# A change to a kernel

A Trainium2 kernel in Tile for eight cores. Each change is traced through the code before it is run; then its result is given, and at the end why.

## The inputs

From the reference program:

~~~python
kernel_name = 'mk_conv_preact_d2_conv_nchw512_9f81dd'
~~~

The reference program's inputs, by name, type and shape, before any split over the cores:

~~~text
x: bfloat16 [8, 512, 64, 64]
L0_conv_Wq: bfloat16 [512, 512]
L0_conv_bq: bfloat16 [512]
L0_conv_Wk: bfloat16 [512, 512]
L0_conv_bk: bfloat16 [512]
L0_conv_Wv: bfloat16 [512, 512]
L0_conv_bv: bfloat16 [512]
L1_conv_norm_g: bfloat16 [512]
L1_conv_norm_b: bfloat16 [512]
L1_conv_in_proj_w: bfloat16 [512, 128]
L1_conv_conv_w: bfloat16 [256, 4]
L1_conv_conv_b: bfloat16 [256]
L1_conv_x_proj_w: bfloat16 [40, 256]
L1_conv_dt_proj_w: bfloat16 [256, 8]
L1_conv_dt_proj_b: bfloat16 [256]
L1_conv_A_log: bfloat16 [256, 16]
L1_conv_D_param: bfloat16 [256]
L1_conv_out_proj_w: bfloat16 [128, 256]
L1_conv_proj_w: bfloat16 [512, 512]
L1_conv_proj_b: bfloat16 [512]
L1_conv_skip_scale: bfloat16 [1]
~~~

## The kernel

This version passes the check below. Parts that the changes do not touch are left out, as marked.

~~~python
from contextlib import ExitStack
import concourse.bass as bass
import concourse.tile as tile
from concourse import mybir
from concourse.libnrt import PhysicalAddress, get_dma_mask_from_physical
from concourse.replica_groups import logical_to_physical_core_id
F = mybir.ActivationFunctionType
ALU = mybir.AluOpType
AX = mybir.AxisListType
f32 = mybir.dt.float32
bf = mybir.dt.bfloat16
ET = mybir.EngineType
N_CORES = 8
C = 512
NC4 = 4
L = 4096
TM = 1024
NBLK = L // TM
STEPS = []
for _b in range(NBLK):
    for _c in range(NC4):
        if (_b, _c) in ((0, 0), (NBLK - 1, NC4 - 1)):
# ... lines 23 to 25 left out
NK = len(STEPS)
FIN = [(b, 0, TM) for b in range(NBLK - 1)] + [(NBLK - 1, 0, 512), (NBLK - 1, 512, 512)]
NFIN = len(FIN)
DH = 2
S = 16
CS = [2, 4, 6, 12]
NCS = len(CS)
GROUPS = [list(range(N_CORES))]
def input_shard_spec():
    return {"x": (("core_a", "core_b", "hbm"), None, None, None)}
def kernel(tc: tile.TileContext, ins: dict, outs: list) -> None:
    nc = tc.nc
    out = outs[0]
    with ExitStack() as ctx:
        ctx.enter_context(nc.allow_low_precision(reason="bf16 operands, fp32 accumulation"))
        ctx.enter_context(nc.allow_non_contiguous_dma(reason="small parameter columns"))
        _body(nc, tc, ins, out, ctx)
def _body(nc, tc, ins, out, ctx):
    const = ctx.enter_context(tc.tile_pool(name="const", bufs=1))
    dram = ctx.enter_context(tc.tile_pool(name="dram", bufs=1, space=bass.MemoryType.DRAM))
    psm = ctx.enter_context(tc.tile_pool(name="psm", bufs=2, space=bass.MemoryType.PSUM))
    every = [
        dram.tile([N_CORES, 128, NC4 * FIN[b][2]], bf, name=f"every{b}", tag=f"every{b}") for b in range(NFIN)
# ... lines 49 to 53 left out
    def P1(shape, dt, name):
        return const.tile(shape, dt, name=name, tag=name)
    def misc():
        return psm.tile([128, 512], f32, name="m", tag="m")
    pro = ctx.enter_context(ExitStack())
    prs = pro.enter_context(tc.tile_pool(name="pro", bufs=1))
    prp = pro.enter_context(tc.tile_pool(name="prp", bufs=1, space=bass.MemoryType.PSUM))
    def Q(shape, dt, name):
        return prs.tile(shape, dt, name=name, tag=name)
# ... lines 63 to 84 left out
    ident = P1([128, 128], bf, "ident")
# ... lines 86 to 107 left out
    def col(name, n, src):
        raw = P1([128, n], bf, name + "_r")
        nc.sync.dma_start(out=raw[:], in_=src.rearrange("(n p) -> p n", p=128))
        o = P1([128, n], f32, name)
        return o, raw
# ... lines 113 to 123 left out
    skip_r = P1([128, 1], bf, "skip_r")
    nc.sync.dma_start(out=skip_r[:], in_=ins["L1_conv_skip_scale"].rearrange("(a b) -> a b", b=1).broadcast_to([128, 1]))
    g_row = Q([128, 512], bf, "g_row")
    nc.sync.dma_start(out=g_row[:], in_=ins["L1_conv_norm_g"].rearrange("(a b) -> a b", a=1).broadcast_to([128, 512]))
    b_row = Q([128, 512], bf, "b_row")
    nc.sync.dma_start(out=b_row[:], in_=ins["L1_conv_norm_b"].rearrange("(a b) -> a b", a=1).broadcast_to([128, 512]))
    nc.sync.dma_start(out=pw[:], in_=ins["L1_conv_proj_w"].rearrange("(n p) k -> p n k", p=128))
    nc.sync.dma_start(out=x0[:], in_=xin[:, :, 0:512])
    dgb = []
    for i in range(2):
        d = dram.tile([4, 128, 128 * S], bf, name=f"dgb{i}", tag=f"dgb{i}")
        for tt in range(4):
            nc.sync.dma_start(
                out=d[tt].rearrange("p (a f) -> p a f", a=2), in_=ztile[:].unsqueeze(1).broadcast_to([128, 2, 1024])
            )
        dgb.append(d)
    norm_g, norm_b, conv_b, dt_b, dparam, proj_b, bv16 = (
        cols[k_][0] for k_ in ("norm_g", "norm_b", "conv_b", "dt_b", "dparam", "proj_b", "bv16")
# ... lines 142 to 152 left out
    w_o = P1([128, 2, 128], bf, "w_o")
    w_p = P1([128, 4, 512], bf, "w_p")
    bias_o = P1([128, 4], f32, "bias_o")
    o_bf = P1([128, 4, 256], bf, "o_bf")
    r2 = P1([128, 4], f32, "r2")
    q2 = P1([128, 4], f32, "q2")
    nc.gpsimd.tensor_scalar(bv16[:], cols["bv16"][1][:], 16.0, None, ALU.mult)
    for nm in ("norm_g", "norm_b", "conv_b", "dt_b", "dparam", "proj_b"):
        nc.gpsimd.tensor_copy(cols[nm][0][:], cols[nm][1][:])
    nc.gpsimd.tensor_copy(conv_w[:], conv_wr[:])
    nc.gpsimd.tensor_copy(skip_f[:], skip_r[:])
    wc = Q([128, 4, 2, 128], bf, "wc")
    for k in range(4):
        for h in range(2):
            nc.gpsimd.tensor_scalar(wc[:, k, h], ipw[:, h], conv_w[:, h, k : k + 1], None, ALU.mult)
    nc.gpsimd.tensor_scalar(skI[:], ident[:], skip_f[:, 0:1], None, ALU.mult)
    for h in range(2):
        nc.gpsimd.tensor_scalar(dI[:, h], ident[:], dparam[:, h : h + 1], None, ALU.mult)
    pg = Q([128, 4, 512], bf, "pg")
    jb = Q([128, 4, 512], bf, "jb")
    rs = Q([128, 4], f32, "rs")
    bo = Q([128, 4], f32, "bo")
    def wtp(dst, src, rows, eng):
        ps = prp.tile([128, 1024], bf, name="wt", tag="wt", bufs=2)
        w = src[0].shape[0]
        for i, s_ in enumerate(src):
            nc.tensor.transpose(ps[:rows, i * w : (i + 1) * w], s_, ident[:w, :w])
        p = ps[:rows, : len(src) * w]
        if eng == "a":
            nc.scalar.copy(dst, p)
        else:
            nc.vector.tensor_copy(dst, p)
# ... lines 185 to 187 left out
    xavp = [prp.tile([128, 2, 256], f32, name=f"xav{i}", tag=f"xav{i}", bufs=1) for i in range(2)]
    xsp = prp.tile([128, 2, 256], f32, name="xsp", tag="xsp", bufs=1)
    def xav_mm(c):
        v = x_sb[:, c].rearrange("p (a i w j) -> p a i w j", a=16, i=4, w=16)
        o = xavp[c // 2][:, c % 2].rearrange("p (a w) -> p a w", w=16)
        for i in range(4):
            for j in range(4):
                nc.tensor.matmul(o, ident[:], v[:, :, i, :, j], start=(i == 0 and j == 0), stop=(i == 3 and j == 3))
    def xs_mm(c):
        v = x_sb[:, c].rearrange("p (n k) -> p n k", k=16)
        for k in range(16):
            nc.tensor.matmul(xsp[:, c - 2], ident[:], v[:, :, k], start=(k == 0), stop=(k == 15))
    st3 = Q([128, 2], f32, "st3")
    HL = L // 2
# ... lines 202 to 219 left out
    def group_norm_coeffs(stats, r, q, nm):
        ps = misc()
        nc.tensor.matmul(ps[:, 0:8], grp[:], stats[:].rearrange("p c k -> p (c k)"), start=True, stop=True)
        mv = Q([128, 4, 2], f32, "mv" + nm)
        nc.vector.tensor_copy(mv[:].rearrange("p c k -> p (c k)"), ps[:, 0:8])
        va = Q([128, 4], f32, "va" + nm)
        nc.vector.tensor_tensor(va[:], mv[:, :, 0], mv[:, :, 0], ALU.mult)
        nc.vector.tensor_tensor(va[:], mv[:, :, 1], va[:], ALU.subtract)
        nc.vector.tensor_scalar(va[:], va[:], 0.0, 1e-5, ALU.max, ALU.add)
        nc.scalar.activation(r[:], va[:], F.Abs_reciprocal_sqrt)
        nc.vector.scalar_tensor_tensor(q[:], mv[:, :, 0], -1.0, r[:], ALU.mult, ALU.mult)
# ... lines 231 to 237 left out
    G = Q([128, 4, 512], bf, "G")
    for ci in range(4):
        ps = misc()
        for oi in range(4):
            nc.tensor.matmul(ps[:], wq[:, oi, ci * 128 : (ci + 1) * 128], wk[:, oi], start=(oi == 0), stop=(oi == 3))
        nc.scalar.copy(G[:, ci], ps[:])
    wkb = Q([128, 4], f32, "wkb")
    ps = misc()
    for ci in range(4):
        for oi in range(4):
# ... lines 248 to 253 left out
    RT = Q([128, 4, 256], bf, "RT")
    for ci in range(4):
        ps = misc()
        for cj in range(4):
            nc.tensor.matmul(ps[:, :256], G[:, cj, ci * 128 : (ci + 1) * 128], xa[:, cj], start=(cj == 0), stop=(cj == 3))
# ... lines 259 to 266 left out
    V = Q([128, 2, 512], bf, "V")
    AT = Q([128, 2, 256], bf, "AT")
# ... lines 269 to 272 left out
    for n in range(2):
        ps = misc()
        for ci in range(4):
            nc.tensor.matmul(ps[:, :256], RT[:, ci, n * 128 : (n + 1) * 128], xa[:, ci], start=(ci == 0), stop=(ci == 3))
        scp.append(ps)
    for n in range(2):
        mx = Q([128, 1], f32, f"mx{n}")
# ... lines 280 to 283 left out
        nc.scalar.activation(e[:], scp[n][:, :256], F.Exp, bias=mx[:, 0:1], scale=isq, accum_out=sm[:, 0:1])
        es.append(e)
        sms.append(sm)
    for n in range(2):
        nc.vector.reciprocal(sms[n][:], sms[n][:])
# ... lines 289 to 292 left out
    nc.scalar.activation(A_neg[:], alog[:], F.Exp)
    nc.gpsimd.tensor_scalar(A_neg[:], A_neg[:], -1.0, None, ALU.mult)
    nc.scalar.activation(dummy[:], dummy[:], F.Abs_reciprocal_sqrt)
    for m in range(2):
        ps = prp.tile([128, 512], f32, name="wt", tag="wt", bufs=2)
# ... lines 298 to 311 left out
    for h in range(2):
        ps = prp.tile([128, 1024], bf, name="wt", tag="wt", bufs=2)
        nc.tensor.transpose(ps[:, :40], xpw[:, h * 128 : (h + 1) * 128], ident[:40, :40])
        nc.vector.tensor_copy(w_xpA[:, h, 0:8], ps[:, 0:8])
        nc.vector.tensor_copy(w_xpB[:, h, 0:S], ps[:, 8:24])
# ... lines 317 to 324 left out
    for co in range(4):
        ps = misc()
        for m in range(2):
            nc.tensor.matmul(ps[:, :256], V[:, m, co * 128 : (co + 1) * 128], AT[:, m], start=(m == 0), stop=(m == 1))
        nc.scalar.activation(o_bf[:, co], ps[:, :256], F.Identity, bias=bv16[:, co : co + 1], accum_out=so[:, co : co + 1])
        nc.vector.scalar_tensor_tensor(w1[:, co], o_bf[:, co], 16.0, xs2[:, co], ALU.mult, ALU.add)
        nc.vector.scalar_tensor_tensor(w1[:, co], w1[:, co], 1.0, o_bf[:, co], ALU.mult, ALU.mult, accum_out=so2[:, co : co + 1])
    nc.vector.scalar_tensor_tensor(st2[:, :, 0], so[:], 16.0, st[:, :, 0], ALU.mult, ALU.add)
    nc.vector.tensor_tensor(st2[:, :, 1], st[:, :, 1], so2[:], ALU.add)
    group_norm_coeffs(st2, r2, q2, "2")
    for j in range(4):
        wtp(w_p[:, j], [pg[:, i, j * 128 : (j + 1) * 128] for i in range(4)], 128, "v")
    pro.close()
    _main(nc, tc, ctx, out, dict(locals()))
class _Act:
    FREE = (F.Identity, F.Copy, F.Square)
    def __init__(self, nc):
        self.nc, self.t, self.table = nc, 0.0, None
    def cost(self, out, func):
        n = 1
        for s_ in out.shape[1:]:
            n *= s_
        c = 0.19 + n * 0.00084
        if func not in self.FREE and func != self.table:
            c += 1.28
        return c
    def activation(self, out, in_, func, **kw):
        self.t += self.cost(out, func)
        if func not in self.FREE:
            self.table = func
        return self.nc.scalar.activation(out, in_, func, **kw)
    def copy(self, out, in_):
        self.t += self.cost(out, F.Copy)
        return self.nc.scalar.copy(out, in_)
def _main(nc, tc, ctx, out, g):
    sc = _Act(nc)
    x0, xin, ident, ones_c, dummy = g["x0"], g["xin"], g["ident"], g["ones_c"], g["dummy"]
    norm_g, norm_b, conv_b, dt_b = g["norm_g"], g["norm_b"], g["conv_b"], g["dt_b"]
    A_neg, skI, dI = g["A_neg"], g["skI"], g["dI"]
    w_xi, w_z, w_xpA, w_xpB, w_dt, w_o, w_p = (g[k] for k in ("w_xi", "w_z", "w_xpA", "w_xpB", "w_dt", "w_o", "w_p"))
    bias_o, o_bf, r2, q2, psm, const = (g[k] for k in ("bias_o", "o_bf", "r2", "q2", "psm", "const"))
    every, cc, pid, dgb = g["every"], g["cc"], g["pid"], g["dgb"]
    UN = DH * S
    NU = NK * UN
    DA_BUFS = 7
    Y_LAG = 4
    CB_AHEAD = 3
    work = ctx.enter_context(tc.tile_pool(name="work", bufs=2))
    psu = ctx.enter_context(tc.tile_pool(name="psu", bufs=2, space=bass.MemoryType.PSUM))
    psy = ctx.enter_context(tc.tile_pool(name="psy", bufs=1, space=bass.MemoryType.PSUM))
    drs = ctx.enter_context(tc.tile_pool(name="drs", bufs=2, space=bass.MemoryType.DRAM))
    def misc():
        return psm.tile([128, 512], f32, name="m", tag="m")
    def miscb():
        return psm.tile([128, 1024], bf, name="mb", tag="m")
    def W(shape, dt, tag, bufs=2):
        return work.tile(shape, dt, name=tag, tag=tag, bufs=bufs)
    negI = const.tile([128, 128], bf, name="negI", tag="negI")
    nc.gpsimd.tensor_scalar(negI[:], ident[:], -1.0, None, ALU.mult)
    hstate = const.tile([128, NC4 * UN], bf, name="hstate", tag="hstate")
    dga, dgc = [], []
    zbox = W([128, 8, 64, NCS], bf, "dgC")
    ztile = zbox[:].rearrange("p t i s -> p (t i s)")[:, :TM]
    nc.gpsimd.memset(ztile, 0.0)
    for i in range(2):
        dga.append(g["dram"].tile([8, 128, 64 * S], bf, name=f"dga{i}", tag=f"dga{i}"))
        dgc.append(g["dram"].tile([8, 128, 64 * NCS], bf, name=f"dgc{i}", tag=f"dgc{i}"))
    def dga_zero(i, q):
        nc.sync.dma_start(
            out=dga[i][2 * q : 2 * q + 2].rearrange("t p f -> p t f"), in_=ztile.unsqueeze(1).broadcast_to([128, 2, TM])
        )
    def dgc_zero(i, q):
        nc.sync.dma_start(
            out=dgc[i][4 * q : 4 * q + 4].rearrange("t p f -> p t f"),
            in_=ztile[:, : 64 * NCS].unsqueeze(1).broadcast_to([128, 4, 64 * NCS]),
        )
    HS = [slice(j * 512, (j + 1) * 512) for j in range(2)]
    hooks = {}
    def at(n, f, *a):
        hooks.setdefault(n, []).append((f, a))
    def run_now(seq):
        for _, f, a in sorted(seq, key=lambda e: e[0]):
            f(*a)
    xn_t, st, ymt = {}, {}, {}
    soft = set()
    def stats_tasks(src, off, TL, need_mu, base, t_sq, add, first=False, b=None):
        nj = TL // 512
        b = {} if b is None else b
        HS = [slice(off + j * 512, off + (j + 1) * 512) for j in range(nj)]
        def sq(j):
            s = W([128, NC4, 512], bf, "t4", 1)
            if first:
                for c in range(NC4):
                    nc.vector.tensor_tensor(s[:, c], src()[:, c, HS[j]], src()[:, c, HS[j]], ALU.mult)
            else:
                sc.activation(s[:], src()[:, :, HS[j]], F.Square)
            b["sq"] = s
        def pm(j):
            p = misc()
            for c in range(NC4):
                nc.tensor.matmul(p[:], ones_c[:], src()[:, c, HS[j]], start=(c == 0), stop=(c == 3))
            b["pm"] = p
        def m2(j):
            if "va" not in b:
                b["va"] = W([128, TM], f32, "va", 1)
                b["rstd"] = W([128, TM], bf, "rstd", 1)
                if need_mu:
                    b["mu"] = W([128, TM], bf, "mu", 1)
            sc.activation(b["va"][:, HS[j]], b["pm"][:], F.Square)
            if need_mu:
                sc.copy(b["mu"][:, HS[j]], b["pm"][:])
        def pq(j):
            p = misc()
            for c in range(NC4):
                nc.tensor.matmul(p[:], ones_c[:], b["sq"][:, c], start=(c == 0), stop=(c == 3))
            b["pq"] = p
        def va(j):
            v = b["va"][:, HS[j]]
            nc.vector.tensor_tensor(v, b["pq"][:], v, ALU.subtract)
            if j == nj - 1:
                v = b["va"][:, off : off + TL]
                nc.vector.tensor_scalar(v, v, 0.0, 1e-5, ALU.max, ALU.add)
        def rsq():
            sc.activation(b["rstd"][:, off : off + TL], b["va"][:, off : off + TL], F.Abs_reciprocal_sqrt)
            if first == 2:
                sc.activation(dummy[:], dummy[:], F.Silu)
        for j in range(nj):
            t = base[j] if isinstance(base, tuple) else base + 2 * j
            add(t, sq, j)
            add(t, pm, j)
            add(t + 1, m2, j)
            add(t + 1, pq, j)
            add(t + 2 + (nj > 1), va, j)
        add(max(t_sq, t + 3), rsq)
        return b
    def ln_in_tasks(blk, off, TL, box, t_h, t_st, t_sq, t_nm, add, first=0, add_rest=None, rest=None, spread=False):
        t0 = TM * blk + off
        nj = TL // 512
        xs = slice(off, off + TL)
        HS = [slice(off + j * 512, off + (j + 1) * 512) for j in range(nj)]
        def xload():
            box["x", off] = W([128, NC4, TL], bf, "xr", 1)
            nc.sync.dma_start(out=box["x", off][:], in_=xin[:, :, t0 : t0 + TL])
# ... lines 468 to 471 left out
        def hp(c, j):
            if "hb" not in box:
                box["hb"] = W([128, NC4, TM], bf, "hb", 1)
            ps = misc()
            a = t0 + j * 512
            nc.tensor.matmul(ps[:], ident[:], box["x", off][:, c, j * 512 : j * 512 + 512], start=True, stop=False)
            ob = o_bf[:, c, a // 16 : a // 16 + 32].unsqueeze(2).broadcast_to([128, 32, 16])
            nc.tensor.matmul(ps[:].rearrange("p (a b) -> p a b", b=16), ident[:], ob, start=False, stop=True)
            box[c, j] = ps
        def ha(c, j):
            sc.activation(box["hb"][:, c, HS[j]], box.pop((c, j))[:], F.Identity, bias=q2[:, c : c + 1], scale=r2[:, c : c + 1])
        for c in range(NC4):
            for j in range(nj):
                t = t_h + ((8, 17, 9, 18, 12, 24, 13, 25)[c * nj + j] if spread else c)
                add(t, hp, c, j)
            for j in range(nj):
                t = t_h + ((8, 17, 9, 18, 12, 24, 13, 25)[c * nj + j] if spread else c)
                add(t + 1, ha, c, j)
        b = stats_tasks(lambda: box["hb"], off, TL, True, t_st, t_sq, add, first, b=box)
        def norm(c):
            if off == 0:
                xn = xn_t[blk, c] = W([128, 3 + TM], bf, "xn", 6)
                if blk == 0:
                    nc.vector.memset(xn[:, 0:3], 0.0)
                else:
                    nc.vector.tensor_copy(xn[:, 0:3], xn_t[blk - 1, c][:, TM : TM + 3])
            d = box["hb"][:, c, xs]
            if spread and c == 0:
                nc.vector.tensor_tensor(b["mu"][:, xs], b["mu"][:, xs], b["rstd"][:, xs], ALU.mult)
            if not spread:
                nc.vector.tensor_tensor(d, d, b["mu"][:, xs], ALU.subtract)
            nc.vector.tensor_tensor(d, d, b["rstd"][:, xs], ALU.mult)
        def xnp(c, j):
            ps = box["n", c, j] = misc()
            nc.tensor.matmul(ps[:], ident[:], box["hb"][:, c, HS[j]], start=True, stop=False)
            nc.tensor.matmul(ps[:], negI[:], b["mu"][:, HS[j]], start=False, stop=True)
        def xnq(c, j):
            o = 3 + off + j * 512
            sc.activation(
                xn_t[blk, c][:, o : o + 512], box.pop(("n", c, j))[:], F.Identity,
                bias=norm_b[:, c : c + 1], scale=norm_g[:, c : c + 1],
            )
        def xna(c):
            sc.activation(
                xn_t[blk, c][:, 3 + off : 3 + off + TL], box["hb"][:, c, xs], F.Identity,
                bias=norm_b[:, c : c + 1], scale=norm_g[:, c : c + 1],
            )
        for c in range(NC4):
            ad, t = (add, t_nm) if c == 0 or add_rest is None else (add_rest, 0)
            dl = rest[c] if rest and c else (0, 10, 25, 33)[c] if spread else c
            ad(t + dl, norm, c)
            if spread:
                for j in range(nj):
                    ad(t + dl + 1, xnp, c, j)
                    ad(t + dl + 2, xnq, c, j)
            else:
                ad(t + dl + 1, xna, c)
    def stage_a_tasks(k, w, add):
        blk, c, off, TL = STEPS[k]
        cur = STEPS[k - 1][3] if k else 512
        nj = TL // 512
        wide = TL == 512
        NT = 4 if wide else 8
# ... lines 535 to 538 left out
        def alloc():
            d["xc"] = W([128, DH, TL], bf, "xc")
            d["zs"] = W([128, DH, TL], bf, "zs")
            d["dt"] = W([128, DH, TL], bf, "dt")
            d["dtxT"] = W([128, NT, 256], bf, "dtxT")
            d["diag"] = W([128, NT, 128 if wide else 64, S], bf, "diag")
            if not wide:
                d["dgC"] = W([128, NT, 64, NCS], bf, "dgC")
            d["cd"] = drs.tile([S, TL], bf, name="cd", tag="cd", bufs=2)
            d["xn"] = xn_t[blk, c]
        def s1p(h, j, z):
            ps = misc()
            xn = d["xn"]
            if z:
                nc.tensor.matmul(ps[:], w_z[:, h], xn[:, off + 3 + j * 512 : off + 515 + j * 512], start=True, stop=True)
            else:
                for tap in range(4):
                    nc.tensor.matmul(ps[:], w_xi[:, tap, h], xn[:, off + tap + j * 512 : off + tap + j * 512 + 512], start=(tap == 0), stop=(tap == 3))
            ps_[h, j, z] = ps
        def s1a(h, j, z):
            ps = ps_.pop((h, j, z))
            if z:
                sc.activation(d["zs"][:, h, HS[j]], ps[:], F.Silu)
            else:
                sc.activation(d["xc"][:, h, HS[j]], ps[:], F.Silu, bias=conv_b[:, h : h + 1])
        order = [(h, j, zz) for j in range(nj) for h in range(DH) for zz in range(2)]
        if k == 0:
            order = [(h, 0, zz) for zz in range(2) for h in range(DH)]
# ... lines 567 to 583 left out
        def rp(j):
            if j == 0:
                d["rows"] = W([24, TL], bf, "rows", 1)
            ps = misc()
            for h in range(DH):
                nc.tensor.matmul(ps[:24], w_xpA[:, h], d["xc"][:, h, HS[j]], start=(h == 0), stop=(h == 1))
            ps_["r", j] = ps
        def ra(j):
            sc.copy(d["rows"][:, HS[j]], ps_.pop(("r", j))[:24])
        def cdd():
            nc.sync.dma_start(out=d["cd"][:], in_=d["rows"][8:24])
        def bp():
            ps = misc()
            SW = S if wide else S + NCS
            for tt in range(NT):
                for q in range(1 if wide else 2):
                    if wide:
                        sl, o = slice(tt * 128, tt * 128 + 128), ps[:, tt * SW : (tt + 1) * SW]
                    else:
                        sl, o = slice(q * 512 + tt * 64, q * 512 + tt * 64 + 64), ps[q * 64 : q * 64 + 64, tt * SW : (tt + 1) * SW]
                    for h in range(DH):
                        nc.tensor.matmul(o, d["xc"][:, h, sl], w_xpB[:, h, 0:SW], start=(h == 0), stop=(h == 1))
            ps_["b"] = ps
        def ba():
            SW = S if wide else S + NCS
            d["bT"] = W([128, NT, SW], bf, "bT", 1)
            sc.copy(d["bT"][:].rearrange("p t s -> p (t s)"), ps_.pop("b")[:, : NT * SW])
        def dgw():
            P = 128 if wide else 64
            for q in range(128 // P):
                v = dg[:, q * P : (q + 1) * P, 0:S]
                ap = [list(a) for a in v.ap]
                dst = bass.AP(v.tensor, v.offset, [[P * S + S, P], ap[0], [1, S]])
                nc.sync.dma_start(out=dst, in_=d["bT"][q * P : (q + 1) * P, :, 0:S])
                if not wide:
                    v = dgc[k % 2][:, q * P : (q + 1) * P, 0:NCS]
                    ap = [list(a) for a in v.ap]
                    dst = bass.AP(v.tensor, v.offset, [[P * NCS + NCS, P], ap[0], [1, NCS]])
                    nc.sync.dma_start(out=dst, in_=d["bT"][q * P : (q + 1) * P, :, S:])
        def dgcr():
            nc.sync.dma_start(
                out=d["dgC"][:].rearrange("p t i s -> p t (i s)"), in_=dgc[k % 2][:].rearrange("t p f -> p t f")
            )
        def dgr(tt):
            nc.sync.dma_start(out=d["diag"][:, tt], in_=dg[tt].rearrange("p (i s) -> p i s", s=S))
        def dgx(tt, eng):
            eng.tensor_tensor(
                d["diag"][:, tt], ident[:].unsqueeze(2).broadcast_to([128, 128, S]),
                d["bT"][:, tt].unsqueeze(1).broadcast_to([128, 128, S]), ALU.mult,
            )
        w2 = w + nw + 1
        if k == 0:
# ... lines 636 to 641 left out
            add(w2 + 0.6, dgw)
            add(w2 + 2.1, dgx, 2, nc.gpsimd)
            add(w2 + 2.1, dgx, 0, nc.vector)
            add(w2 + 2.2, dgr, 3)
        else:
            for j in range(nj):
                add(w2, rp, j)
                add(w2 + 1, ra, j)
# ... lines 650 to 657 left out
        def dp(h, j):
            ps = misc()
            nc.tensor.matmul(ps[:], w_dt[:, h * 128 : (h + 1) * 128], d["rows"][0:8, HS[j]], start=True, stop=True)
            ps_["d", h, j] = ps
        def da(h, j):
            sc.activation(d["dt"][:, h, HS[j]], ps_.pop(("d", h, j))[:], F.Softplus, bias=dt_b[:, h : h + 1])
        w3 = w2 + (3 if cur == 512 else 5)
        if k == 0:
            add(w3 + 2, lambda: sc.activation(dummy[:], dummy[:], F.Exp))
            add(w3 + 5.1, dgx, 1, nc.vector)
        od = [(h, j) for h in range(DH) for j in range(nj)]
        add(w3, dp, *od[0])
        add(w3, dp, *od[1])
# ... lines 671 to 674 left out
        for o in od[2:]:
            add(w3 + 2, da, *o)
        pe_ = nc.gpsimd if cur == 1024 else nc.vector
        def dx():
            d["dtx"] = W([128, DH, TL], bf, "t4", 1)
            for h in range(DH):
                pe_.tensor_tensor(d["dtx"][:, h], d["dt"][:, h], d["xc"][:, h], ALU.mult)
        def a0c():
            d["dt0"] = W([128, DH], f32, "dt0", 2)
            nc.gpsimd.tensor_copy(d["dt0"][:], d["dt"][:, :, 0])
        def a0e():
            d["a0"] = W([128, DH, S], f32, "a0", 2)
            for h in range(DH):
                sc.activation(d["a0"][:, h], A_neg[:, h], F.Exp, scale=d["dt0"][:, h : h + 1])
        def a0m(h):
            d["c0", h] = W([128, S], bf, f"c0{h}", 2)
            nc.gpsimd.tensor_tensor(
                d["c0", h][:], d["a0"][:, h], hstate[:, c * UN + h * S : c * UN + (h + 1) * S], ALU.mult
            )
        if blk > 0 or off > 0:
            add(w3 + 3, a0c)
            add(w3 + 5, a0e)
            add(w3 + 6, a0m, 0)
            add(k * UN + 4 if off > 0 else w3 + 6, a0m, 1)
        def tpp(tg):
            ps = miscb()
            for i in range(4):
                tt = tg * 4 + i
                for h in range(DH):
                    o = slice(i * 256 + h * 128, i * 256 + h * 128 + 128)
                    if wide:
                        nc.tensor.transpose(ps[:, o], d["dtx"][:, h, tt * 128 : tt * 128 + 128], ident[:])
                    else:
                        for q in range(2):
                            sl = d["dtx"][:, h, q * 512 + tt * 64 : q * 512 + tt * 64 + 64]
                            nc.tensor.transpose(ps[q * 64 : q * 64 + 64, o], sl, ident[:])
            ps_["t", tg] = ps
        def tpa(tg):
            sc.copy(d["dtxT"][:, tg * 4 : tg * 4 + 4].rearrange("p t d -> p (t d)"), ps_.pop(("t", tg))[:])
        w4 = w3 + (5 if k == 0 else 6 if cur == 1024 else 11 if wide else 7)
        add(w3 + (4 if k == 0 else 3 if cur == 1024 else 10 if wide else 6), dx)
        for tg in range(NT // 4):
            add(w4 + tg, tpp, tg)
            add(w4 + tg + 1, tpa, tg)
        soft.add(w3 + nj)
        return [w + 1 + i for i in range(nw)] + ([w3 + 1] if nj > 1 else [])
    def info(n):
        k, i = divmod(n, UN)
        h, s = divmod(i, S)
        return k, i, h, s, STEPS[k][3]
    def cont(k):
        return STEPS[k][0] > 0 or STEPS[k][2] > 0
    def exp_u(n):
        k, i, h, s, TL = info(n)
        t = W([128, TM], f32, "dA", DA_BUFS)
        sc.activation(t[:, :TL], st[k]["dt"][:, h], F.Exp, scale=A_neg[:, h, s : s + 1])
        dA[n] = t
    def cb_u(n):
        k, i, h, s, TL = info(n)
        t = W([128, TM], bf, "cb", 5)
        nc.sync.dma_start(out=t[:, :TL], in_=st[k]["cd"][s : s + 1, :].broadcast_to([128, TL]))
        cb[n] = t
    def mm_u(n):
        k, i, h, s, TL = info(n)
        d = st[k]
        t = psu.tile([128, TM], f32, name="u", tag="u")
        hs = slice(h * 128, (h + 1) * 128)
        if TL == 512:
            for tt in range(4):
                f0 = tt == 0 and cont(k)
                nc.tensor.matmul(t[:, tt * 128 : tt * 128 + 128], d["dtxT"][:, tt, hs], d["diag"][:, tt, :, s], start=True, stop=not f0)
                if f0:
                    nc.tensor.matmul(t[:, 0:1], ident[:], d["c0", h][:, s : s + 1], start=False, stop=True)
        else:
            for tt in range(8):
                for q in range(2):
                    r = slice(q * 64, q * 64 + 64)
                    o = q * 512 + tt * 64
                    f0 = o == 0 and cont(k)
                    nc.tensor.matmul(t[:, o : o + 64], d["dtxT"][r, tt, hs], d["diag"][r, tt, :, s], start=True, stop=not f0)
                    if f0:
                        nc.tensor.matmul(t[:, 0:1], ident[:], d["c0", h][:, s : s + 1], start=False, stop=True)
        u[n] = t
    def scan_u(n):
        k, i, h, s, TL = info(n)
        t = W([128, TM], bf, "hh", 5)
        nc.vector.tensor_tensor_scan(t[:, :TL], dA.pop(n)[:, :TL], u.pop(n)[:, :TL], 0.0, ALU.mult, ALU.add)
        hh[n] = t
    def is_c(n):
        k, i, h, s, TL = info(n)
        skip = {0: (12, 18, 20, 22, 28), 1: (12, 22, 28), 2: (12, 20, 22, 28), 3: (12, 22, 28)}[STEPS[k][1]]
        return TL == 1024 and s in CS and i not in skip
    def tp_c(n):
        ps = miscb()
        for tt in range(8):
            for q in range(2):
                sl = hh[n][:, q * 512 + tt * 64 : q * 512 + tt * 64 + 64]
                nc.tensor.transpose(ps[q * 64 : q * 64 + 64, tt * 128 : tt * 128 + 128], sl, ident[:])
        cps[n] = ps
    def cp_c(n):
        t = W([128, 8, 128], bf, "hT", 2)
        sc.copy(t[:].rearrange("p t d -> p (t d)"), cps.pop(n)[:])
        z[n] = t
    def z_u(n):
        k, i, h, s, TL = info(n)
        blk, c, off, _ = STEPS[k]
        if not is_c(n):
            t = W([128, TM], bf, "z", 6)
            e = nc.vector if n >= NU - 1 else nc.gpsimd
            e.tensor_tensor(t[:, :TL], hh[n][:, :TL], cb.pop(n)[:, :TL], ALU.mult)
            z[n] = t
        if blk * TM + off + TL < L:
            idx = c * UN + i
            nc.sync.dma_start(out=hstate[:, idx : idx + 1], in_=hh[n][:, TL - 1 : TL])
    def y_u(n):
        k, i, h, s, TL = info(n)
        if s == 0:
            ybox[0] = psy.tile([128, TM], f32, name="y", tag="y")
        y = ybox[0]
        zz = z.pop(n)
        if is_c(n):
            for tt in range(8):
                for q in range(2):
                    r = slice(q * 64, q * 64 + 64)
                    o = q * 512 + tt * 64
                    nc.tensor.matmul(y[:, o : o + 64], zz[r, tt], st[k]["dgC"][r, tt, :, CS.index(s)], start=False, stop=False)
        for j in range(TL // 512):
            if not is_c(n):
                nc.tensor.matmul(y[:, HS[j]], ident[:], zz[:, HS[j]], start=(s == 0), stop=False)
            if s == S - 1:
                nc.tensor.matmul(y[:, HS[j]], dI[:, h], st[k]["xc"][:, h, HS[j]], start=False, stop=True)
    def ycopy(k, h):
        TL = STEPS[k][3]
        if h == 0:
            st[k]["yg"] = W([128, DH, TL], bf, "yg", 1)
        sc.copy(st[k]["yg"][:, h], ybox[0][:, :TL])
    def gate(k, h):
        v = st[k]["yg"][:, h]
        e = nc.gpsimd if STEPS[k][3] == TM else nc.vector
        e.tensor_tensor(v, v, st[k]["zs"][:, h], ALU.mult)
    def op_p(k, j):
        blk, c, off, _ = STEPS[k]
        d = st[k]
        ps = misc()
        for h in range(DH):
            nc.tensor.matmul(ps[:], w_o[:, h], d["yg"][:, h, HS[j]], start=(h == 0), stop=False)
        nc.tensor.matmul(ps[:], skI[:], d["xn"][:, off + 3 + j * 512 : off + 515 + j * 512], start=False, stop=True)
        d["op", j] = ps
    def op_a(k, j):
        blk, c, off, _ = STEPS[k]
        if blk not in ymt:
            ymt[blk] = W([128, NC4, TM], bf, "ym", 1)
        sc.copy(ymt[blk][:, c, off + j * 512 : off + j * 512 + 512], st[k].pop(("op", j))[:])
    def final_x(box, blk):
        box["x"] = W([128, NC4, TM], bf, "xr", 1)
        nc.sync.dma_start(out=box["x"][:], in_=xin[:, :, blk * TM : (blk + 1) * TM])
    def final_tasks(fi, xbox, t_st, t_sq, t_nm, t_pr, t_send, t_out, add, pieces, sp=1):
        blk, off, TL = FIN[fi]
        t0 = blk * TM + off
        nj = TL // 512
        box = {}
        xs = slice(off, off + TL)
        HX = [slice(off + j * 512, off + (j + 1) * 512) for j in range(nj)]
        last = fi == NFIN - 1
        b = {} if last else stats_tasks(lambda: ymt[blk], off, TL, False, t_st, t_sq, add, False)
        def norm(c):
            v = ymt[blk][:, c, xs]
            nc.vector.tensor_tensor(v, v, b["rstd"][:, xs], ALU.mult)
        if not last:
            for c in range(NC4):
                add(t_nm + c // 2, norm, c)
        if not off:
            add(t_pr - 5, final_x, xbox, blk)
        def pp(o, j):
            if "osb" not in box:
                box["osb"] = W([128, NC4, TL], bf, "hb", 1)
            ym = ymt[blk]
            a = t0 + j * 512
            ps = misc()
            for c in range(NC4):
                nc.tensor.matmul(ps[:], w_p[:, c, o * 128 : (o + 1) * 128], ym[:, c, HX[j]], start=(c == 0), stop=False)
            nc.tensor.matmul(ps[:], ident[:], xbox["x"][:, o, HX[j]], start=False, stop=False)
            ob = o_bf[:, o, a // 16 : a // 16 + 32].unsqueeze(2).broadcast_to([128, 32, 16])
            nc.tensor.matmul(ps[:].rearrange("p (a b) -> p a b", b=16), ident[:], ob, start=False, stop=True)
            box[o, j] = ps
        def pa(o, j):
            sc.activation(box["osb"][:, o, HS[j]], box.pop((o, j))[:], F.Identity, bias=bias_o[:, o : o + 1])
        if last:
            ym = ymt[blk]
            osb = box["osb"] = W([128, NC4, TL], bf, "hb", 1)
            xo = W([128, NC4, TL], bf, "dgC")
            sq = W([128, NC4, TL], bf, "t4", 1)
            va = W([128, TM], f32, "va", 1)
            tm = W([128, NC4, TL], bf, "xc")
            pj = {}
            stp = {}
            def xop(o):
                ps = box[o] = misc()
                a = t0
                nc.tensor.matmul(ps[:], ident[:], xbox["x"][:, o, xs], start=True, stop=False)
                ob = o_bf[:, o, a // 16 : a // 16 + 32].unsqueeze(2).broadcast_to([128, 32, 16])
                nc.tensor.matmul(ps[:].rearrange("p (a b) -> p a b", b=16), ident[:], ob, start=False, stop=True)
            def xoa(o):
                sc.activation(xo[:, o], box.pop(o)[:], F.Identity, bias=bias_o[:, o : o + 1])
            def sq3():
                sc.activation(sq[:, 0:3], ym[:, 0:3, xs], F.Square)
            def st3():
                for nm, v in (("m", lambda c: ym[:, c, xs]), ("q", lambda c: sq[:, c])):
                    p = stp[nm] = misc()
                    for c in range(3):
                        nc.tensor.matmul(p[:], ones_c[:], v(c), start=(c == 0), stop=False)
            def pj3(g):
                t = psu.tile([128, TM], f32, name="u", tag="u")
                for o in (2 * g, 2 * g + 1):
                    pj[o] = t[:, (o % 2) * 512 : (o % 2) * 512 + 512]
                    for c in range(3):
                        nc.tensor.matmul(pj[o], w_p[:, c, o * 128 : (o + 1) * 128], ym[:, c, xs], start=(c == 0), stop=False)
            def rest():
                d = st[NK - 1]
                yh = ybox[0]
                nc.vector.tensor_tensor(d["yg"][:, 1], yh[:, :TL], d["zs"][:, 1], ALU.mult)
                op = psy.tile([128, TM], f32, name="y", tag="y")[:, :TL]
                nc.tensor.matmul(op, skI[:], d["xn"][:, off + 3 : off + 515], start=True, stop=False)
                for h in range(DH):
                    nc.tensor.matmul(op, w_o[:, h], d["yg"][:, h], start=False, stop=(h == 1))
                nc.vector.tensor_copy(ym[:, 3, xs], op)
                sc.activation(sq[:, 3], op, F.Square)
                nc.tensor.matmul(stp["m"][:], ones_c[:], ym[:, 3, xs], start=False, stop=True)
                nc.tensor.matmul(stp["q"][:], ones_c[:], sq[:, 3], start=False, stop=True)
                v = va[:, :TL]
                sc.activation(v, stp["m"][:], F.Square)
                for o in range(NC4):
                    nc.tensor.matmul(pj[o], w_p[:, 3, o * 128 : (o + 1) * 128], ym[:, 3, xs], start=False, stop=True)
                nc.vector.tensor_tensor(v, stp["q"][:], v, ALU.subtract)
                nc.vector.tensor_scalar(v, v, 0.0, 1e-5, ALU.max, ALU.add)
                sc.activation(v, v, F.Abs_reciprocal_sqrt)
                for o in range(NC4):
                    nc.vector.tensor_tensor(tm[:, o], pj[o], v, ALU.mult)
                    e = nc.vector if o % 2 else nc.gpsimd
                    e.tensor_tensor(osb[:, o], tm[:, o], xo[:, o], ALU.add)
            o_ = t_st
            for o in range(NC4):
                add(o_ + 2 * o, xop, o)
                add(o_ + 2 * o + 1, xoa, o)
            add(o_ + 7, sq3)
            add(o_ + 8, st3)
            add(NU, pj3, 0)
            add(NU, lambda: sc.activation(dummy[:], dummy[:], F.Abs_reciprocal_sqrt))
            box["rest"] = rest
            box["pj3"] = pj3
        i = 0
        for o in range(0 if last else NC4):
            for j in range(nj):
                t = t_pr + (sp[i] if isinstance(sp, tuple) else i * sp)
                add(t, pp, o, j)
                add(t + 1, pa, o, j)
                i += 1
        od = out.rearrange("r (c p) h w -> r c p (h w)", p=128)
        def send(pi, c0, c1, parts=1, last=True):
            osb = box["osb"]
            recv = cc.sems[fi + pi]
            cols = slice(c0 * TL, c1 * TL)
            for arm in tc.SwitchCoreId([ET.Pool], n=128):
                rank = arm.logical % N_CORES
                root = logical_to_physical_core_id(arm.logical - rank)
                pa_ = PhysicalAddress.from_phys(root)
                cc.remote_dma(
                    every[fi][rank][:, cols], osb[:, c0:c1].rearrange("p c t -> p (c t)"), remote_sem=recv,
                    pid=pa_.pnc, routing_id=pa_.rid, dma_engine_mask=get_dma_mask_from_physical(arm.pa.phys, root),
                )
                if rank == 0 and last:
                    inc = 0
                    for r in range(N_CORES):
                        src = logical_to_physical_core_id(arm.logical + r)
                        inc += bin(get_dma_mask_from_physical(src, root)).count("1")
                    acq = cols if parts == 1 else slice(0, NC4 * TL)
                    cc.wait_inc(recv, inc * parts, acquire=[every[fi][r][:, acq] for r in range(N_CORES)])
        def put(rc):
            with tc.If(pid == 0):
                for r, c0, c1 in rc:
                    nc.sync.dma_start(
                        out=od[r, c0:c1, :, t0 : t0 + TL].rearrange("c p t -> p c t"),
                        in_=every[fi][r][:, c0 * TL : c1 * TL].rearrange("p (c t) -> p c t", t=TL),
                    )
        if pieces == 1:
            if TL == TM:
                for i, t in enumerate(t_send):
                    add(t, send, 0, i, i + 1, NC4, i == NC4 - 1)
            else:
                add(t_send, send, 0, 0, NC4)
            allp = [(r, c, c + 1) for r in range(N_CORES) for c in range(NC4)]
            if fi == NFIN - 2:
                for r in range(N_CORES):
                    add(t_out + r // 2, put, [(r, 0, NC4)])
            else:
                for i in range(0, 32, 2):
                    j = i // 2
                    add(t_out + (2 * j if j < 6 else UN - 21 + 2 * j), put, allp[i : i + 2])
        else:
            h = NC4 // pieces
            for p in range(pieces):
                box["send", p] = lambda p=p: send(p, p * h, (p + 1) * h)
                box["put", p] = lambda p=p: put([(r, p * h, (p + 1) * h) for r in range(N_CORES)])
        return box
    dA, cb, u, hh, z, cps, ybox = {}, {}, {}, {}, {}, {}, [None]
    pre = []
    def eadd(n, f, *a):
        pre.append((n, f, a))
    box0 = {}
    ln_in_tasks(0, 0, 512, box0, 0, 5, 9, 11, eadd, 2, at, (0, 18, 34, 64))
    stage_a_tasks(0, 20, eadd)
    ln_in_tasks(0, 512, 512, box0, 0, 5, 8, 9, lambda n, f, *a: (at if n >= 0 else eadd)(n, f, *a), 1, at, (0, 20, 37, 67))
    run_now(pre)
    for i in range(2):
        for q in range(4):
            at(i * 24 + 8 + q * 3, dga_zero, i, q)
        for q in range(2):
            at(i * 24 + 20 + q * 3, dgc_zero, i, q)
    noexp = set()
    SIL = 12
    for k in range(NK):
        blk, c, off, TL = STEPS[k]
        o = k * UN
        if k > 0:
            nj = STEPS[k - 1][3] // 512
            at(o + 6, gate, k - 1, 1)
            for j in range(nj):
                at(o + 8, op_p, k - 1, j)
                at(o + 9, op_a, k - 1, j)
        at(o + 21, gate, k, 0)
        if c == 0 and blk > 0:
            final_tasks(blk - 1, {}, o + 10, o + 17, o + 18, o + 17, (o + 28, o + 32, o + 36, o + 41), o + UN + 10, at, 1, (3, 8, 10, 13, 15, 17, 19, 21))
        if k == NK - 1:
            xlast = {}
            final_tasks(NFIN - 2, xlast, o + 10, o + 13, o + 14, o + 16, o + 25, o + 29, at, 1, 2)
            flast = []
            at(o + 22, lambda: flast.append(final_tasks(NFIN - 1, xlast, o + 23, 0, 0, 0, 0, 0, at, 2)))
        if c == 1 and blk + 1 < NBLK:
            ln_in_tasks(blk + 1, 0, TM, {}, o + 18, (o + UN + 1, o + UN + 18), o + UN + 23, o + UN + 25, at, spread=True)
        if k + 1 < NK:
            noexp.update(stage_a_tasks(k + 1, o + SIL, at))
    for n in range(CB_AHEAD):
        cb_u(n)
    mm_u(0)
    ex = 0
    yn = 0
    fin = {}
    slot_end = 0.0
    sc.t = 0.0
    for n in range(NU + Y_LAG + 2):
        TL = info(min(n, NU - 1))[4]
        dur = 2.25 if TL == 1024 else 1.18
        slot_end = max(slot_end, fin.get(n, 0.0)) + dur
        sc.t = max(sc.t, slot_end - dur)
        if n + 1 < NU:
            mm_u(n + 1)
        while yn <= n - Y_LAG and yn <= NU:
            if yn == NU:
                break
            if yn % S == 0 and yn > 0 and ybox[0] is not None:
                kk, ii = divmod(yn - 1, UN)
                ycopy(kk, ii // S)
                ybox[0] = None
                break
            y_u(yn)
            yn += 1
        for f, a in hooks.pop(n, []):
            f(*a)
        if n > 0 and n - 1 < NU and is_c(n - 1):
            tp_c(n - 1)
        if n > 1 and n - 2 < NU and is_c(n - 2):
            cp_c(n - 2)
        while ex < NU and ex < n + DA_BUFS and (n not in noexp or ex <= n):
            c = 0.19 + STEPS[ex // UN][3] * 0.00084
            near = any(n + a in noexp or n + a in soft for a in (1, 2, 3))
            if n > 0 and ex > n + 1 and sc.t + c > slot_end + (1.5 if near else 0.8):
                break
            exp_u(ex)
            fin[ex] = sc.t
            ex += 1
        if n < NU:
            if n + CB_AHEAD < NU and not is_c(n + CB_AHEAD):
                cb_u(n + CB_AHEAD)
            scan_u(n)
            z_u(n)
            hh.pop(n - 2, None)
    assert not hooks, sorted(hooks)
    fl = flast[0]
    fl["pj3"](1)
    fl["rest"]()
    for p in range(2):
        fl["send", p]()
    for p in range(2):
        fl["put", p]()
~~~

## The check

Each version is built for the chip and then run in the instruction-level simulator with its race detector on. The run must end, and the outputs must be finite and agree with the reference within bounds. A version can fail by a data race, a semaphore race, a deadlock, NaN or inf, wrong values, a read of memory that it has not written, or a refusal by the build. The simulator fills memory that was never written with NaN and refuses most reads of bytes that still belong to an earlier tile. Tile gives a tile its slot at its first write; tiles of one tag take their slots in the order in which the code first writes them, while other ready work may be reordered; a deadlock over slots is found when the kernel is built.

## Change 1, to the kernel above

~~~diff
--- before.py
+++ after.py
@@ -810,7 +810,7 @@
         sc.copy(st[k]["yg"][:, h], ybox[0][:, :TL])
     def gate(k, h):
         v = st[k]["yg"][:, h]
-        e = nc.gpsimd if STEPS[k][3] == TM else nc.vector
+        e = nc.gpsimd if STEPS[k][3] == TM and (h == 0 or STEPS[k + 1][3] == TM) else nc.vector
         e.tensor_tensor(v, v, st[k]["zs"][:, h], ALU.mult)
     def op_p(k, j):
         blk, c, off, _ = STEPS[k]
@@ -845,18 +845,19 @@
                 add(t_nm + c // 2, norm, c)
         if not off:
             add(t_pr - 5, final_x, xbox, blk)
-        def pp(o, j):
+        def pp(o, j, g):
             if "osb" not in box:
                 box["osb"] = W([128, NC4, TL], bf, "hb", 1)
             ym = ymt[blk]
             a = t0 + j * 512
-            ps = misc()
-            for c in range(NC4):
-                nc.tensor.matmul(ps[:], w_p[:, c, o * 128 : (o + 1) * 128], ym[:, c, HX[j]], start=(c == 0), stop=False)
-            nc.tensor.matmul(ps[:], ident[:], xbox["x"][:, o, HX[j]], start=False, stop=False)
-            ob = o_bf[:, o, a // 16 : a // 16 + 32].unsqueeze(2).broadcast_to([128, 32, 16])
-            nc.tensor.matmul(ps[:].rearrange("p (a b) -> p a b", b=16), ident[:], ob, start=False, stop=True)
-            box[o, j] = ps
+            if g == 0:
+                ps = box[o, j] = misc()
+                nc.tensor.matmul(ps[:], ident[:], xbox["x"][:, o, HX[j]], start=True, stop=False)
+                ob = o_bf[:, o, a // 16 : a // 16 + 32].unsqueeze(2).broadcast_to([128, 32, 16])
+                nc.tensor.matmul(ps[:].rearrange("p (a b) -> p a b", b=16), ident[:], ob, start=False, stop=False)
+            ps = box[o, j]
+            for c in (0, 1) if g == 0 else (2, 3):
+                nc.tensor.matmul(ps[:], w_p[:, c, o * 128 : (o + 1) * 128], ym[:, c, HX[j]], start=False, stop=(c == 3))
         def pa(o, j):
             sc.activation(box["osb"][:, o, HS[j]], box.pop((o, j))[:], F.Identity, bias=bias_o[:, o : o + 1])
         if last:
@@ -897,6 +898,7 @@
                 nc.tensor.matmul(op, skI[:], d["xn"][:, off + 3 : off + 515], start=True, stop=False)
                 for h in range(DH):
                     nc.tensor.matmul(op, w_o[:, h], d["yg"][:, h], start=False, stop=(h == 1))
+                pj3(1)
                 nc.vector.tensor_copy(ym[:, 3, xs], op)
                 sc.activation(sq[:, 3], op, F.Square)
                 nc.tensor.matmul(stp["m"][:], ones_c[:], ym[:, 3, xs], start=False, stop=True)
@@ -918,7 +920,7 @@
                 add(o_ + 2 * o + 1, xoa, o)
             add(o_ + 7, sq3)
             add(o_ + 8, st3)
-            add(NU, pj3, 0)
+            add(NU - 1, pj3, 0)
             add(NU, lambda: sc.activation(dummy[:], dummy[:], F.Abs_reciprocal_sqrt))
             box["rest"] = rest
             box["pj3"] = pj3
@@ -926,8 +928,9 @@
         for o in range(0 if last else NC4):
             for j in range(nj):
                 t = t_pr + (sp[i] if isinstance(sp, tuple) else i * sp)
-                add(t, pp, o, j)
-                add(t + 1, pa, o, j)
+                add(t, pp, o, j, 0)
+                add(t + 1, pp, o, j, 1)
+                add(t + 2, pa, o, j)
                 i += 1
         od = out.rearrange("r (c p) h w -> r c p (h w)", p=128)
         def send(pi, c0, c1, parts=1, last=True):
@@ -997,18 +1000,19 @@
         o = k * UN
         if k > 0:
             nj = STEPS[k - 1][3] // 512
-            at(o + 6, gate, k - 1, 1)
+            q = 2 if nj == 1 else 0
+            at(o + 6 - q // 2, gate, k - 1, 1)
             for j in range(nj):
-                at(o + 8, op_p, k - 1, j)
-                at(o + 9, op_a, k - 1, j)
+                at(o + 8 - q, op_p, k - 1, j)
+                at(o + 9 - q, op_a, k - 1, j)
         at(o + 21, gate, k, 0)
         if c == 0 and blk > 0:
-            final_tasks(blk - 1, {}, o + 10, o + 17, o + 18, o + 17, (o + 28, o + 32, o + 36, o + 41), o + UN + 10, at, 1, (3, 8, 10, 13, 15, 17, 19, 21))
+            final_tasks(blk - 1, {}, o + 10, o + 17, o + 18, o + 17, (o + 28, o + 35, o + 39, o + 43), o + UN + 12, at, 1, (2, 8, 13, 15, 17, 19, 21, 23))
         if k == NK - 1:
             xlast = {}
-            final_tasks(NFIN - 2, xlast, o + 10, o + 13, o + 14, o + 16, o + 25, o + 29, at, 1, 2)
+            final_tasks(NFIN - 2, xlast, o + 8, o + 11, o + 12, o + 13, o + 22, o + 29, at, 1, 2)
             flast = []
-            at(o + 22, lambda: flast.append(final_tasks(NFIN - 1, xlast, o + 23, 0, 0, 0, 0, 0, at, 2)))
+            at(o + 21, lambda: flast.append(final_tasks(NFIN - 1, xlast, o + 22, 0, 0, 0, 0, 0, at, 2)))
         if c == 1 and blk + 1 < NBLK:
             ln_in_tasks(blk + 1, 0, TM, {}, o + 18, (o + UN + 1, o + UN + 18), o + UN + 23, o + UN + 25, at, spread=True)
         if k + 1 < NK:
@@ -1060,7 +1064,6 @@
             hh.pop(n - 2, None)
     assert not hooks, sorted(hooks)
     fl = flast[0]
-    fl["pj3"](1)
     fl["rest"]()
     for p in range(2):
         fl["send", p]()
~~~

### Trace

1. Hunks in order.
- `gate`: the engine choice reads `STEPS[k + 1]`; tiles `yg`, `zs`.
- `pp(o, j, g)`: one PSUM group on tag `m` (psm, 2 slots, one bank each) is split over two calls. The identity and `o_bf` matmuls come first, then `w_p` for c = 0, 1, and c = 2, 3 in the second call.
- `rest`: `pj3(1)` now sits after the `op` matmuls; tag `u`.
- `add(NU - 1, pj3, 0)` was at `NU`.
- Hook times: `pp` at t and t+1, `pa` at t+2.
- `q`: gate, `op_p` and `op_a` come earlier after a 512-wide step.
- New `final_tasks` times for blocks 0 to 2, for FIN `NFIN-2`, and for the last piece.
- The outer `fl["pj3"](1)` is removed.

2. Gate: can `STEPS[k + 1]` run off the end? The call `gate(k, 0)` stops at `h == 0`. The call `gate(k - 1, 1)` reads `STEPS[k]`, which exists. The list takes 16 (block, c) pairs with two split, and FIN and `STEPS[k][3]` fit NK = 18, with 0, 1, 16 and 17 being 512 wide. The only step whose engine changes is k = 15, which goes to Vector. Its operands are bf16 SBUF tiles and legal there.

3. Gate at o+5: is `yg[:, 1]` written by then? With Y_LAG = 4, `y_u(o-1)` is traced at n = o+3. At n = o+4, `yn = o` is a multiple of 16 and `ybox[0]` is set, so `ycopy(k-1, 1)` runs and the loop breaks. The gate at o+5 follows, then `op_p` at o+6 and `op_a` at o+7. The writes precede the reads, and Tile adds the waits.

4. Start and stop flags of `pp`. With g = 0 the first matmul is `ident[:], xbox["x"]...` with `start=True` over all 512 columns. The `ob` matmul and c = 0, 1 follow with `start=False, stop=False`. With g = 1, c = 2 has stop False and c = 3 stop True. The PSUM page of the Trainium skill says that `first_mm` clears the whole bank over the written quadrants and that later matmuls add where the bit is set. The tile is a full bank of its own, so groups issued between g = 0 and g = 1 lie in other banks. The sum has the same terms as before.

5. Inputs of the earlier `pp`, blocks 0 to 2. `t_pr + 2` = o+19. Stats: `sq`/`pm` at 10 and 12, `rsq` at 17, `norm` for c = 0, 1 at o+18 and c = 2, 3 at o+19. Call g = 0 at o+19 reads c = 0, 1, and g = 1 at o+20 reads c = 2, 3. `final_x` is at o+12. All are written first in code order.

6. Sends against `pa`. `pa` falls at 17+sp+2: 21, 27, 32, 34, 36, 38, 40, 42. The sends at 28, 35, 39 and 43 need pairs finished by 27, 34, 38 and 42. Each is satisfied. `put` starts at o+44, after the wait in the send at 43. The last is o+44+32-21+30 = o+85; for k = 13 that is 501, below NU = 576, so `assert not hooks` is met.

7. FIN `NFIN-2` with o = 544. `op_a` of step 16 is at o+7, `sq`/`pm` at 8, `m2`/`pq` at 9, `va` at 10, `rsq` at max(11, 11) = 11. `norm` is at 12 and 13. `pp` g = 0 is at 13, 15, 17, 19, g = 1 one later, `pa` at 15 to 21. The send at o+22 finds all four. `final_x` at o+8 precedes the `ident` matmul at 13. Tag `t4` was last read by the transposes of step 17's preparation, before o+8. Unaffected there.

8. Slots of tag `m` with a group held from t to t+2. Consecutive trips: `pa(i)` at t+2 is added before `pp(i+1, 0)`, so one slot is held at a time. Other users such as `rp`, `dp` and `tp_c` are drained by Scalar instructions that need no later `m` tile.

9. The tight trip is the last one, in blocks 0 to 2. Tile A is `pp(3, 1, 0)` at o+40, g = 1 is at o+41 and `pa` at o+42. The next step's `op_p` calls fall at o+32+8 = o+40 as well: B for j = 0 and C for j = 1, both after A in the hook list. Does C wait for ever? C needs A or B released. B's reader `op_a` at o+41 is the first write of the new `ym` tile (1 slot) when the next block starts. That write waits for the old `ym`, whose last reader is A's g = 1. A's release waits on `pa`, then on g = 1.

10. Followed further: g = 1 is traced after C on TensorE, so strict code order would close a cycle. However, g = 1 first-writes no tile; it adds into A, and its `ym` and `w_p` operands are ready since o+19. Only first writes of one tag keep code order; other ready work may go ahead of a first write that lacks a slot. So g = 1 can be placed before C, `pa` frees A, C gets the slot, the old `ym` is freed and `op_a` runs. The dependency graph itself has no edge from g = 1 or `pa` to C. In hook order at o+41, g = 1 also precedes `op_a`.

11. Tags `hb` and `xr`. `osb` is first written at o+21, after the previous `hb` readers (at most about 92 slots into a 96-slot span from the c = 1 step). The next `hp` is at o+32+18+8 = o+58, after the send at 43. The `xr` reader is last at o+40. The `xload` placement in ln_in_tasks is partly left out; its DMA would wait for release, and no printed `pp` depends on it.

12. The last piece. Its tasks are created at o+21 and start at o+22, so no hook lands in a popped slot. `xop` is at 22, 24, 26, 28, `xoa` one later, `sq3` at 29. `st3` at 30 takes both `m` slots until `rest`. Does anything ask for `m` after 30? `pp` ended at 21, `tp_c` needs TL 1024, and `rest` uses `psu` and `psy`. Nothing does.

13. `pj3(0)` at n = 575: no `mm_u` is issued there since 576 is not below NU. Live `u` tiles are 574 and 575; scan 574 was traced at n = 574 and frees one. `pj3(1)` in `rest` takes the slot freed by scan 575. `pj[2]` and `pj[3]` are set there before `w_p[:, 3...]` and `tm` use them. The group opens with c = 0, `start=True`, in separate banks. The lines of mm_u left out do not bear on this.

14. Weighing: numeric order, sends and semaphore counts hold on the printed lines. The riskiest new access is C at o+40 beside the held A and the single `ym` slot; the g = 1 call, which needs no new slot, is what lets it proceed. A build that kept TensorE in strict code order there would find a deadlock, which is the remaining doubt. The forecast is a pass.

Verdict before the run: it passes the check (chance of passing: 79 in 100).

### Result

The version deadlocked.

~~~text
concourse.bass_interp.DeadlockException: Deadlock detected!
Tile m_7883 (needed by I-7884, InstMatmult from kernel.py::820) is waiting for a slot of tag 'm' (without tag= or offset=, a tile's tag is its name) of pool 'psm' (bufs=2); all of that tag's slots are held by m_7874, m_7879.
Tile ym_7920 (needed by I-7921, InstTensorCopy from kernel.py::358) is waiting for a slot of tag 'ym' (without tag= or offset=, a tile's tag is its name) of pool 'work' (bufs=1); all of that tag's slots are held by ym_1565.
If the tiles on a line above must be live at the same time, raise bufs= for their tag or give some of them another tag.
Core 0, ins I-7885, InstMatmult from kernel.py::820 deadlocked waiting for instruction I-7884, InstMatmult from kernel.py::820 to start in instruction I-7885
Core 0, ins I-7886, InstMatmult from kernel.py::821 deadlocked waiting for instruction I-7885, InstMatmult from kernel.py::820 to start in instruction I-7886
Core 0, ins I-7899, InstMatmult from kernel.py::754 deadlocked waiting for instruction I-7886, InstMatmult from kernel.py::821 to start in instruction I-7899
Core 0, ins I-7900, InstMatmult from kernel.py::756 deadlocked waiting for instruction I-7899, InstMatmult from kernel.py::754 to start in instruction I-7900
Core 0, ins I-7901, InstMatmult from kernel.py::754 deadlocked waiting for instruction I-7900, InstMatmult from kernel.py::756 to start in instruction I-7901
Core 0, ins I-7901, InstMatmult from kernel.py::754 deadlocked waiting for instruction I-7899, InstMatmult from kernel.py::754 to start in instruction I-7901
Core 0, ins I-7902, InstMatmult from kernel.py::754 deadlocked waiting for instruction I-7900, InstMatmult from kernel.py::756 to start in instruction I-7902
Core 0, ins I-7902, InstMatmult from kernel.py::754 deadlocked waiting for instruction I-7899, InstMatmult from kernel.py::754 to start in instruction I-7902
[cut]
~~~

## Trying a fix

Steps 9 and 14 found it: m_7874 is A, m_7879 is B, I-7884 at line 820 asks for C's m_7883, and ym_7920 waits for ym_1565. The tuple's 23 sets it off. A repair must trace A's second call before `op_p` at o+40; the message is cut.

~~~diff
--- before.py
+++ after.py
@@ -1008,5 +1008,5 @@
         at(o + 21, gate, k, 0)
         if c == 0 and blk > 0:
-            final_tasks(blk - 1, {}, o + 10, o + 17, o + 18, o + 17, (o + 28, o + 35, o + 39, o + 43), o + UN + 12, at, 1, (2, 8, 13, 15, 17, 19, 21, 23))
+            final_tasks(blk - 1, {}, o + 10, o + 17, o + 18, o + 17, (o + 28, o + 35, o + 39, o + 43), o + UN + 12, at, 1, (2, 8, 10, 13, 15, 17, 19, 21))
         if k == NK - 1:
             xlast = {}
~~~

The last group now runs at o+38 and o+39, and its `pa` at o+40 precedes both `op_p` calls in the hook list. The old `ym` is fully read before C asks for a slot. The `pa` calls fall at 21, 27, 29, 32, 34, 36, 38 and 40, before their sends. The remaining risk is a left-out user of tag `m` meeting a held group, or a fault in the last piece that this deadlock hid; both look small. Chance of passing: 84 in 100.

The patched version passed the check.

The run confirms that removing the overlap at `o + 40` cures the fault and that nothing was hidden behind it; the patched version was not run on a chip. It gives up the change's later spacing: the last six groups start two or three hooks earlier. "A repair must trace A's second call before `op_p`" is too strong: before the second `op_p` call would break this cycle too.

## Why change 1 failed

In this kernel TensorE keeps code order, so a matmul that lacks a PSUM slot holds back every TensorE instruction traced after it, ready or not. The rule is read from the message, where `mm_u` matmuls into another tile wait behind `op_p`; the rest comes from the code. Before the change the last `pp` was whole at `o + 38` and its `pa` at `o + 39`, so no open group met `op_p`. After it, C waited for the slot of A or B: A's `pa` needed the second call, which stood behind C on TensorE, and B's `op_a` needed the `ym` slot that the same call still had to read.

On a chip. The build stops while the instructions are being ordered, so no program exists and nothing reaches a chip.

The trace in hindsight. Step 9 set out the right tiles, and step 10 then dismissed the cycle: "So g = 1 can be placed before C". It took the freedom to reorder ready work as permission for one TensorE matmul to pass an earlier TensorE matmul that lacks a slot. The same step's line that the dependency graph has no edge from g = 1 to C falls too, since the message lists start-order edges between TensorE matmuls of different tiles. Step 14 named strict TensorE order as the remaining doubt, yet still weighed the case as a pass.

Step 8 names `rp`, `dp` and `tp_c`, but its claim that the other users are drained by instructions that "need no later `m` tile" fails for `op_p`, which it leaves out: `op_a` has to wait for the one `ym` slot, and so for the second half of the open group. Step 13 speaks of left-out lines of `mm_u`, but that function is printed whole; nothing turns on it.

The comparison with the passing kernel was available in print. Adding 17 to the last entry of each `sp` tuple shows the last `pp` moving from before the `op_p` hooks onto the same hook number, with its second half after them.

To carry over. When a change splits one PSUM accumulation group over two scheduling points and TensorE is held to code order, as under `tc.manual_schedule()`, list every TensorE instruction between the halves that first writes a tile, of the same tag or another, and follow what frees each slot with TensorE kept in code order. Include single-slot tags such as `ym` that the draining copy must obtain and that the second half still reads.
